# A change to a kernel

A Trainium2 kernel in raw Bass. Each change is traced through the code before it is run; then its result is given, and at the end why.

## The inputs

From the reference program:

~~~python
kernel_name = 'mk_seq_preln_d1_jaxref_r8_d7b363'
_drawn_inputs = setup_inputs
def setup_inputs(seed: int=0):
    np.random.seed(seed)
    _w = jnp.asarray
    def _L0_attn_setup():
        import jax, jax.numpy as jnp
        import numpy as np
        NUM_HEADS = 16
        DIM = 128
        key = jax.random.key(seed)
        kx, kwq, kbq, kwk, kbk = jax.random.split(key, 5)
        B, N, C = (2, 256, DIM)
        s = 1.0 / np.sqrt(C)
        return {'x': jax.random.normal(kx, (B, N, C), dtype=jnp.float32), 'Wq': jax.random.normal(kwq, (C, C), dtype=jnp.float32) * s, 'bq': jax.random.normal(kbq, (C,), dtype=jnp.float32) * 0.01, 'Wk': jax.random.normal(kwk, (C, C), dtype=jnp.float32) * s, 'bk': jax.random.normal(kbk, (C,), dtype=jnp.float32) * 0.01}
    _L0_attn_in = _L0_attn_setup()
    def _L0_ffn_setup():
        import jax, jax.numpy as jnp
        import numpy as np
        D_MODEL = 128
        N_EXPERTS = 8
        TOP_K = 2
        FFN_HIDDEN = 4 * D_MODEL
        key = jax.random.key(seed)
        ks = jax.random.split(key, 6)
        def xavier(k, shape):
            fan_in, fan_out = (shape[-2], shape[-1])
            lim = jnp.sqrt(6.0 / (fan_in + fan_out))
            return jax.random.uniform(k, shape, jnp.float32, -lim, lim)
        x = jax.random.normal(ks[0], (4, 256, D_MODEL), jnp.float32)
        w_gate = xavier(ks[1], (N_EXPERTS, D_MODEL))
        W1 = xavier(ks[2], (N_EXPERTS, D_MODEL, FFN_HIDDEN))
        b1 = jnp.zeros((N_EXPERTS, FFN_HIDDEN), jnp.float32)
        W2 = xavier(ks[3], (N_EXPERTS, FFN_HIDDEN, D_MODEL))
        b2 = jnp.zeros((N_EXPERTS, D_MODEL), jnp.float32)
        return {'x': x, 'w_gate': w_gate, 'W1': W1, 'b1': b1, 'W2': W2, 'b2': b2}
    _L0_ffn_in = _L0_ffn_setup()
    _d = {'L0_attn_x': _L0_attn_in['x'], 'L0_attn_Wq': _L0_attn_in['Wq'], 'L0_attn_bq': _L0_attn_in['bq'], 'L0_attn_Wk': _L0_attn_in['Wk'], 'L0_attn_bk': _L0_attn_in['bk'], 'L0_ffn_w_gate': _L0_ffn_in['w_gate'], 'L0_ffn_W1': _L0_ffn_in['W1'], 'L0_ffn_b1': _L0_ffn_in['b1'], 'L0_ffn_W2': _L0_ffn_in['W2'], 'L0_ffn_b2': _L0_ffn_in['b2']}
    _x0 = _d['L0_attn_x']
    _d['L0_attn_x'] = jax.random.normal(jax.random.fold_in(jax.random.key(seed), 1), (4, 512, 128), dtype=_x0.dtype)
    del _x0
    return _d
def setup_inputs(seed=0):
    import zlib
    import numpy as np
    out = dict(_drawn_inputs(seed))
    spreads = {'L0_ffn_b1': (0.0, 0.1), 'L0_ffn_b2': (0.0, 0.1)}
    factors = {'L0_attn_bq': 37.686, 'L0_attn_bk': 3.684}
    for name, (base, spread) in spreads.items():
        noise = np.random.default_rng([zlib.crc32(name.encode()), seed]).standard_normal(out[name].shape)
        drawn = base * np.exp(spread * noise) if base else spread * noise
        out[name] = jnp.asarray(drawn.astype(out[name].dtype))
    for name, factor in factors.items():
        out[name] = (out[name] * factor).astype(out[name].dtype)
    return out
~~~

## The kernel

This version passes the check below. Parts that the changes do not touch are left out, as marked.

~~~python
from contextlib import ExitStack
import numpy as np
import concourse.bass as bass
from concourse import mybir
ALU = mybir.AluOpType
ACT = mybir.ActivationFunctionType
AX = mybir.AxisListType
F32 = mybir.dt.float32
F16 = mybir.dt.float16
U32 = mybir.dt.uint32
I32 = mybir.dt.int32
P = 128
WSCALE = 64.0
EPS = 1e-5
def preln_attention_moe(nc, x, wq, bq, wk, bk, w_gate, W1, b1, W2, b2, out):
    B, N, C = x.shape
    H, Dh = 16, C // 16
    E, _, F = W1.shape
    T = N // P
    G = H // 4
    HC = F // P
    NB = 15
    SLOTS_B = NB * P
    NQ = 4
# ... lines 25 to 29 left out
    with ExitStack() as ctx:
# ... lines 31 to 36 left out
        xs = [nc.dram_tensor(f"xs{b}", [SLOTS_B, 2 * C], F16, kind="Internal").ap() for b in range(B)]
        ys = [nc.dram_tensor(f"ys{b}", [SLOTS_B, C], F32, kind="Internal").ap() for b in range(B)]
# ... lines 39 to 44 left out
        sel = sb("sel", [P, HC, P], F16)
# ... lines 46 to 57 left out
        bst = wblk_flat[0:36, 0:4 * E * P].bitcast(F32).rearrange("p (n e h) -> p n e h", n=2, e=E)
        bst16 = wblk_flat[0:36, 4 * E * P:6 * E * P].rearrange("p (n e h) -> p n e h", n=2, e=E)
        xt = sb("xt", [P, 3, T, C], F32)
# ... lines 61 to 70 left out
        qT0 = sb("qT0", [P, 2, G, N], F16)
        qT1 = sb("qT1", [P, 2, N], F16)
        kT = sb("kT", [P, G, N], F16)
        kTm = sb("kTm", [P, 2, G, 4, N], F16)
        probs = sb("probs", [P, 4, 2, N], F32)
        avs = sb("avs", [P, 2, N], F32)
        rden = sb("rden", [P, 2, T, 4], F32)
        att = sb("att", [P, T, C], F32)
        x1 = sb("x1", [P, B, T, C], F32)
# ... lines 80 to 86 left out
        wgt = sb("wgt", [P, B, T, 2], F32)
# ... lines 88 to 98 left out
        pos = sb("pos", [P, B, 2, T], U32)
        upto = sb("upto", [P, NB, E], F32)
        exp_f = sb("exp_f", [P, NB], F32)
        exp_i = sb("exp_i", [P, B, NB + 1], I32)
        xg = sb("xg", [P, NB, 2 * C], F16)
# ... lines 104 to 115 left out
        AV = psum("AV", [P, N], F32)
# ... lines 117 to 126 left out
        s_bst = sem("s_bst")
        s_zero = sem("s_zero")
        s_fill = sem("s_fill")
# ... lines 130 to 137 left out
        x_in = [sem(f"x_in{b}") for b in range(B)]
        ln_ve = [sem("ln1_ve"), sem("ln2_ve")]
        ln_rstd = [sem("ln1_rstd"), sem("ln2_rstd")]
        ln_done = [sem("ln1_done"), sem("ln2_done")]
# ... lines 142 to 160 left out
        exp_done = sem("exp_done")
        av_step = sem("av_step")
        av_done = sem("av_done")
        x1_done = sem("x1_done")
# ... lines 165 to 172 left out
        xg_in = [sem(f"xg_in{q}") for q in range(NQ)]
# ... lines 174 to 177 left out
        yev_done = sem("yev_done")
        ys_out = [sem("ys_out0"), sem("ys_out1")]
        gath = sem("gath")
        res_done = sem("res_done")
# ... lines 182 to 195 stand in the diff
            return len(blocks_after(b)) + LAG if b else 0
        def group_of(v):
            return NQ * (v // NB) + v % NB // 4
        def group_len(gq):
            return 4 if gq % NQ < NQ - 1 else NB - 4 * (NQ - 1)
        def group_first(gq):
            return NB * (gq // NQ) + 4 * (gq % NQ)
        def prep_in_att(b):
# ... lines 204 to 284 stand in the diff
            for i in range(steps(b)):
                m_end = min(m_next + sm_count_step(b, i), B * SM_N)
                sm_step[b, i] = [divmod(m, SM_N) for m in range(m_next, m_end)]
                m_next = m_end
        assert m_next == B * SM_N
        block = ctx.enter_context(nc.Block())
        @block.sync
        def _(sp):
            sp.dma_start(xt[:, 0, :, :], x[0].rearrange("(t p) c -> p t c", p=P)).then_inc(x_in[0], 16)
            sp.dma_start(wqk[:, 0:C], wq).then_inc(s_w, 16)
            sp.dma_start(wqk[:, C:2 * C], wk).then_inc(s_w, 16)
            sp.dma_start(bqk[:, 0:C], bq.partition_broadcast(P)).then_inc(s_w, 16)
            sp.dma_start(bqk[:, C:2 * C], bk.partition_broadcast(P)).then_inc(s_w, 16)
            sp.dma_start(w1[:, :, :], W1.rearrange("e d h -> d e h")).then_inc(s_wf[0], 16)
            sp.dma_start(rows[:, :], w_gate).then_inc(s_rows, 16)
            for b in (1, 2):
# ... lines 301 to 312 stand in the diff
                else:
                    sp.wait_ge(exp_done, PAIRS * (b - 1))
                    sp.wait_ge(sm_max, SM_N * (b - 1))
                if b == 0:
                    sp.wait_ge(kT_done, n + 1)
                else:
                    sp.wait_ge(misc_free, misc_no["k", b, n] + 1)
                gs = slice(2 * n, 2 * n + 2)
                for j in range(4):
                    sp.dma_start(kTm[32 * j:32 * j + 32, b % 2, gs, j, :], kT[32 * j:32 * j + 32, gs, :]).then_inc(km_in[n], 16)
            def load_slots(f):
                sp.wait_ge(scat, 16 * 8 * (f + 1))
                if f >= 1:
                    sp.wait_ge(misc_full, misc_no["xg", NQ * f - 1] + 1)
                for q in range(NQ):
                    js = slice(4 * q, min(4 * q + 4, NB))
                    sp.dma_start(xg[:, js, :], xs[f].rearrange("(j p) c -> p j c", p=P)[:, js, :]).then_inc(xg_in[q], 16)
            def fetch_weights(v):
                f, j = v // NB, v % NB
                if v == 0:
                    sp.wait_ge(s_wl, E)
                    sp.wait_ge(s_bl, 2)
                    sp.wait_ge(s_bh, 2)
                if j == 0:
                    sp.wait_ge(ex_done, f + 1)
                if v >= RW:
                    sp.wait_ge(up_full, v - RW + 1)
                e = sp.value_load(exp_i[0:1, f, j:j + 1], min_val=0, max_val=E - 1)
                sp.dma_start(wblk[:, v % RW, :], wpk[:, bass.ds(e, 1), :].rearrange("p a w -> p (a w)")).then_inc(w_in[v % RW], 16)
            def store_slots(gq):
                f, q = gq // NQ, gq % NQ
                sp.wait_ge(yev_done, gq + 1)
                js = slice(4 * q, 4 * q + group_len(gq))
                sp.dma_start(ys[f].rearrange("(j p) c -> p j c", p=P)[:, js, :],
                             ysb[:, gq % 2, 0:group_len(gq), :]).then_inc(ys_out[gq % 2], 16)
            def store_out(b):
                sp.wait_ge(res_done, b + 1)
# ... lines 350 to 355 stand in the diff
                        spread_k(b + 1, n)
                if b == 0:
                    sp.wait_ge(x1_done, G)
                    sp.dma_start(xt[:, 0, :, :], x[3].rearrange("(t p) c -> p t c", p=P)).then_inc(x_in[3], 16)
                if b >= 1:
                    load_slots(b - 1)
                    for v in blocks_after(b)[0:RW]:
                        fetch_weights(v)
                if b >= 2:
                    store_out(b - 2)
# ... lines 366 to 373 stand in the diff
                        store_slots(group_of(v))
            store_out(B - 2)
            store_out(B - 1)
            sp.wait_ge(out_dma, 16 * B)
        @block.gpsimd
        def _(pool):
# ... lines 380 to 384 left out
            def inv_sqrt(b, ln):
                pool.wait_ge(ln_ve[ln], b + 1)
                pool.tensor_tensor(rstd[:, ln, :], ve[:, ln, :], neg_half[:, :], ALU.pow).then_inc(ln_rstd[ln], 1)
            link(pool.memset(ident[:, :], 0.0))
            pool.memset(neg_half[:, :], -0.5).then_inc(s_const, 1)
            pool.affine_select(out=ident[:, :], in_=ident[:, :], compare_op=ALU.not_equal, fill=1.0,
                               base=0, pattern=[[-1, P]], channel_multiplier=1).then_inc(s_const, 1)
# ... lines 392 to 397 stand in the diff
            pool.iota(iota8i[:, :], pattern=[[1, E]], base=0, channel_multiplier=0)
            pool.iota(thr_i[:, :, :], pattern=[[0, E], [P, 4]], base=0, channel_multiplier=0)
            pool.iota(blk_i[:, :, :], pattern=[[1, NB], [0, E]], base=0, channel_multiplier=0).then_inc(s_grid, 1)
            pool.memset(wpk[:, :, 2 * F:WB], 0.0).then_inc(s_wz, 1)
# ... lines 402 to 408 left out
            for r0 in (0, 32):
                pool.affine_select(out=sel[:, :, :], in_=sel[:, :, :], compare_op=ALU.not_equal, fill=1.0,
                                   base=-r0, pattern=[[-1, HC], [0, P]], channel_multiplier=1)
                link(pool.affine_select(out=two[:, :], in_=two[:, :], compare_op=ALU.not_equal, fill=1.0 / WSCALE,
                                        base=-r0, pattern=[[0, P]], channel_multiplier=1))
            pool.memset(xg[:, :, :], 0.0).then_inc(s_zero, 1)
# ... lines 415 to 424 left out
            def rest_bias():
# ... lines 426 to 428 left out
                pool.tensor_tensor(wpk[32:32 + HC, :, 2 * F:WB], bst[32:32 + HC, 0, :, :],
                                   bst16[32:32 + HC, 0, :, :], ALU.subtract).then_inc(s_bl, 1)
                pool.tensor_tensor(b2p[32:33, :, :], bst[32:33, 1, :, :], bst16[32:33, 1, :, :], ALU.subtract).then_inc(s_bl, 1)
# ... lines 432 to 435 left out
            def scatter(b, k):
                r, t = k % 2, k // 2
                if k == 0:
                    pool.wait_ge(pos_done, b + 1)
                    pool.wait_ge(x2lo_done, b + 1)
                    if b == 0:
                        pool.wait_ge(s_fill, 16 * B)
                pool.indirect_dma_start(out=xs[b], out_offset=bass.IndirectOffsetOnAxis(ap=pos[:, b, r, t:t + 1], axis=0),
                                        in_=x2s[:, t, :, :].rearrange("p a c -> p (a c)"), in_offset=None,
                                        bounds_check=SLOTS_B - 1).then_inc(scat, 16)
            def gather(f):
                for par in range(2):
                    pool.wait_ge(ys_out[par], 16 * (NQ // 2) * (f + 1))
# ... lines 449 to 452 left out
                    pool.indirect_dma_start(out=yg[:, t, r, :], out_offset=None, in_=ys[f],
                                            in_offset=bass.IndirectOffsetOnAxis(ap=pos[:, f, r, t:t + 1], axis=0),
                                            bounds_check=SLOTS_B - 1).then_inc(gath, 16)
            def scatter_all(b):
# ... lines 457 to 470 stand in the diff
            lo_part(2, 1)
            scatter_all(0)
            inv_sqrt(3, 0)
            inv_sqrt(1, 1)
# ... lines 475 to 479 left out
            inv_sqrt(2, 1)
# ... lines 481 to 483 left out
            inv_sqrt(3, 1)
# ... lines 485 to 489 left out
        def _(act):
            qv = qkf[:, :, 0:C].rearrange("p t (h d) -> p t h d", d=Dh)
            kv = qkf[:, :, C:2 * C].rearrange("p t (h d) -> p t h d", d=Dh)
            def hi_part(b, n):
                if b == 0:
                    act.wait_ge(qk_done, 2)
                else:
                    act.wait_ge(misc_free, misc_no["pr", b, 1] + 1)
                if b == 0 and n < 4:
                    act.wait_ge(s_aug0, 3)
                if b == 0 and n == 4:
                    act.wait_ge(s_aug_v, 1)
                qb, vb = q_aug[:, b % 2, :, :, :], v_aug[:, b % 2, :, :, :]
                dst, src = [(k_aug[:, :, :, 0:8], kv), (k_aug[:, :, :, 8:16], kv), (qb[:, :, :, 0:8], qv),
                            (qb[:, :, :, 16:24], qv), (vb[:, :, :, 0:8], kv)][n]
                act.activation(dst, src, ACT.Copy).then_inc(aug_hi, 1)
            def first_kT(n):
                act.wait_ge(kT_full, n + 1)
                act.activation(kT[:, 2 * n:2 * n + 2, :].rearrange("p g n -> p (g n)"), SM16[n],
                               ACT.Copy).then_inc(kT_done, 1)
            def take_kT(b, n):
                act.wait_ge(misc_full, misc_no["k", b, n] + 1)
                act.wait_ge(km_in[n], 64 * b)
                act.activation(kT[:, 2 * n:2 * n + 2, :].rearrange("p g n -> p (g n)"), MISC16,
                               ACT.Copy).then_inc(misc_free, 1)
            def take_qr(b, g):
                act.wait_ge(misc_full, misc_no["qr", b, g] + 1)
                act.activation(qT1[:, g % 2, :], MISC16[:, 0:N], ACT.Copy).then_inc(misc_free, 1)
            for n in range(4):
                hi_part(0, n)
            for n in range(2):
                first_kT(n)
            hi_part(0, 4)
            act.wait_ge(misc_full, misc_no["rows",] + 1)
            act.activation(cols[:, :], MISC[:, 0:E], ACT.Copy).then_inc(misc_free, 1)
            take_qr(0, 0)
            def take_xg(gq):
                act.wait_ge(misc_full, misc_no["xg", gq] + 1)
                n = group_len(gq)
                act.activation(xgT[:, gq % 2, 0:n, :, :].rearrange("p j a n -> p (j a n)"), MISC16[:, 0:2 * P * n],
                               ACT.Copy).then_inc(misc_free, 1)
# ... lines 531 to 535 left out
            def take_y(gq):
                act.wait_ge(down_done, group_first(gq) + group_len(gq))
                if gq >= 2:
                    act.wait_ge(ys_out[gq % 2], 16 * (gq // 2))
                n = group_len(gq)
                act.activation(ysb[:, gq % 2, 0:n, :].rearrange("p j c -> p (j c)"), Y[gq % 2][:, 0:P * n],
                               ACT.Copy).then_inc(yev_done, 1)
# ... lines 543 to 545 left out
            def take_x2(b):
                act.wait_ge(misc_full, misc_no["x2", b] + 1)
                act.activation(x2f[:, :], MISC[:, :], ACT.Copy).then_inc(misc_free, 1)
                act.wait_ge(ln_done[1], T * (b + 1))
                if b >= 1:
                    act.wait_ge(scat, 16 * 2 * T * b)
                act.activation(x2s[:, :, 0, :], xn[:, 1, :, :], ACT.Copy).then_inc(x2hi_done, 1)
            def split_w1(e):
                act.wait_ge(s_wf[0], 16)
                act.activation(w1[:, e, :], w1[:, e, :], ACT.Copy, scale=WSCALE).then_inc(s_wfs, 1)
                act.wait_ge(s_wfs, e + 1)
                act.activation(wpk[:, e, 0:F], w1[:, e, :], ACT.Copy).then_inc(s_wh, 1)
            def split_bias(k):
                b1_32, b2_32 = slice(32, 32 + HC), slice(32, 33)
                if k == 0:
                    act.wait_ge(s_bst, 64)
                    act.wait_ge(s_wz, 2)
                    act.activation(bst[b1_32, 0, :, :], bst[b1_32, 0, :, :], ACT.Copy, scale=WSCALE).then_inc(s_wfs, 1)
                if k == 1:
                    act.activation(bst[b2_32, 1, :, :], bst[b2_32, 1, :, :], ACT.Copy, scale=WSCALE).then_inc(s_wfs, 1)
                if k == 2:
                    act.wait_ge(s_wfs, E + 2)
                    act.activation(bst16[b1_32, 0, :, :], bst[b1_32, 0, :, :], ACT.Copy).then_inc(s_b16, 1)
                if k == 3:
                    act.activation(bst16[b2_32, 1, :, :], bst[b2_32, 1, :, :], ACT.Copy).then_inc(s_b16, 1)
                if k == 4:
                    act.activation(wpk[0:HC, :, 2 * F:WB], bst[0:HC, 0, :, :], ACT.Copy, scale=WSCALE).then_inc(s_bh, 1)
                if k == 5:
                    act.activation(b2p[0:1, :, :], bst[0:1, 1, :, :], ACT.Copy, scale=WSCALE).then_inc(s_bh, 1)
            def empty_misc(job):
                if job[0] == "k":
                    take_kT(job[1], job[2])
                if job[0] == "qr":
                    take_qr(job[1], job[2])
                if job[0] == "xg":
# ... lines 581 to 586 stand in the diff
                if n >= 4:
                    act.wait_ge(av_step, (n - 4) // 2 + 1)
# ... lines 589 to 627 stand in the diff
                            take_y(group_of(v))
                for v in todo[steps(b) - LAG - 1:] if b else []:
                    if v + 1 == group_first(group_of(v)) + group_len(group_of(v)):
                        take_y(group_of(v))
            gate_exp(B - 1)
        @block.vector
        def _(dve):
# ... lines 635 to 639 left out
            def ln_moments(ln, src):
                for t in range(T):
                    last = dve.bn_stats(stats[:, ln, t, :], src[:, t, :])
                link(last)
                for t in range(T):
                    last = dve.bn_aggr(mv[:, ln, t, :], stats[:, ln, t, :])
                link(last)
                dve.tensor_scalar(ve[:, ln, :], mv[:, ln, :, 1], EPS, None, ALU.add).then_inc(ln_ve[ln], 1)
            def ln_apply(b, ln, src):
                dve.wait_ge(ln_rstd[ln], b + 1)
                for t in range(T):
                    dve.tensor_scalar(xn[:, ln, t, :], src[:, t, :], mv[:, ln, t, 0:1], rstd[:, ln, t:t + 1],
                                      ALU.subtract, ALU.mult).then_inc(ln_done[ln], 1)
            def first_add_bias(n):
                dve.wait_ge(qk_full, n + 1)
                dve.tensor_tensor(qkf[:, 2 * n:2 * n + 2, :], SM[n][:, :].rearrange("p (t c) -> p t c", t=2),
                                  bqk[:, :].unsqueeze(1).broadcast_to([P, 2, 2 * C]), ALU.add).then_inc(qk_done, 1)
            def add_bias(b, n):
                dve.wait_ge(misc_full, misc_no["pr", b, n] + 1)
                dve.wait_ge(aug_hi, 5 * b)
                dve.wait_ge(aug_lo, 2 * b)
                dve.tensor_tensor(qkf[:, 2 * n:2 * n + 2, :], MISC[:, :].rearrange("p (t c) -> p t c", t=2),
                                  bqk[:, :].unsqueeze(1).broadcast_to([P, 2, 2 * C]), ALU.add).then_inc(misc_free, 1)
# ... lines 663 to 689 left out
            def take_out(b, g):
# ... lines 691 to 694 left out
                dve.tensor_tensor(att[:, :, cols_g].rearrange("p t (j d) -> p t j d", d=Dh),
                                  ot[:, :, :, 0:8],
                                  rden[:, g % 2, :, :].unsqueeze(3).broadcast_to([P, T, 4, Dh]),
                                  ALU.mult).then_inc(misc_free, 1)
                dve.wait_ge(misc_free, misc_no["out", b, g] + 1)
                dve.tensor_tensor(x1[:, b, :, cols_g], xt[:, b % 3, :, cols_g], att[:, :, cols_g],
                                  ALU.add).then_inc(x1_done, 1)
            def per_tile(a, n):
                return a.unsqueeze(2).broadcast_to([P, T, n])
            def top_two(b):
                dve.wait_ge(misc_full, misc_no["lg", b] + 1)
                dve.tensor_copy(lgs[:, :, :], MISC[:, 0:T * E].rearrange("p (t e) -> p t e", e=E)).then_inc(misc_free, 1)
                dve.wait_ge(misc_free, misc_no["lg", b] + 1)
# ... lines 708 to 713 left out
            def choose(b):
                link(dve.tensor_copy(topf[:, :, :], topi[:, :, 0:2]))
                for r in range(2):
                    last = dve.tensor_tensor(pickd[:, r, :, :], iota8[:, :].unsqueeze(1).broadcast_to([P, T, E]),
# ... lines 718 to 723 left out
            def count_blocks(b):
                dve.wait_ge(misc_full, misc_no["rk", b] + 1)
                link(dve.tensor_tensor(over[:, :, :], MISC[:, 128:128 + E].unsqueeze(2).broadcast_to([P, E, 4]),
# ... lines 727 to 732 left out
            def place(b):
                dve.scalar_tensor_tensor(out=pos_e[:, :, :], in0=first[:, :].unsqueeze(1).broadcast_to([P, T, E]),
                                         scalar=float(P), in1=MISC[:, 64:64 + T * E].rearrange("p (t e) -> p t e", e=E),
                                         op0=ALU.mult, op1=ALU.add).then_inc(misc_free, 1)
                dve.wait_ge(misc_free, misc_no["rk", b] + 1)
# ... lines 738 to 742 left out
            def name_blocks(b):
                link(dve.tensor_tensor(upto[:, :, :], nblk[:, 3, E:2 * E].unsqueeze(1).broadcast_to([P, NB, E]),
# ... lines 745 to 753 left out
            def finish(b):
                dve.wait_ge(gath, 16 * 2 * T * (b + 1))
                for t in range(T):
                    last = dve.scalar_tensor_tensor(out=x1[:, b, t, :], in0=yg[:, t, 0, :], scalar=wgt[:, b, t, 0:1],
                                                    in1=x1[:, b, t, :], op0=ALU.mult, op1=ALU.add)
                link(last)
                for t in range(T):
                    last = dve.scalar_tensor_tensor(out=x1[:, b, t, :], in0=yg[:, t, 1, :], scalar=wgt[:, b, t, 1:2],
                                                    in1=x1[:, b, t, :], op0=ALU.mult, op1=ALU.add)
                last.then_inc(res_done, 1)
            def empty_misc(job):
                if job[0] == "x":
                    take_xT(job[1])
                if job[0] == "pr":
                    add_bias(job[1], job[2])
                if job[0] == "q":
                    take_qT(job[1], job[2])
                if job[0] == "out":
                    take_out(job[1], job[2])
                if job[0] == "lg":
                    top_two(job[1])
                if job[0] == "rk":
                    count_blocks(job[1])
                    place(job[1])
# ... lines 778 to 783 stand in the diff
                    dve.wait_ge(x2hi_done, b)
                ln_apply(b, 1, x1[:, b, :, :])
            dve.memset(q_aug[:, 0, :, :, :].rearrange("p t h r -> p (t h r)").bitcast(U32), 0).then_inc(s_aug0, 1)
            dve.memset(k_aug[:, :, :, :].rearrange("p t h r -> p (t h r)").bitcast(U32), 0).then_inc(s_aug0, 1)
            load_moments(0)
            dve.memset(k_aug[:, :, :, 24:25], 1.0).then_inc(s_aug0, 1)
            ln_apply(0, 0, xt[:, 0, :, :])
# ... lines 791 to 801 left out
            dve.wait_ge(s_grid, 1)
            dve.memset(nblk[:, :, :], 0.0)
            dve.tensor_copy(iota8[:, :], iota8i[:, :])
# ... lines 805 to 811 stand in the diff
                    for job in misc_of_slot(b, s):
# ... lines 813 to 824 stand in the diff
                        name_blocks(0)
                    if b == 1 and s == 8 or b >= 2 and s == 3:
# ... lines 827 to 838 stand in the diff
                        row_max(bb, m)
                    for job in misc_of_step(b, i):
                        empty_misc(job)
# ... lines 842 to 851 stand in the diff
            gate_weights(B - 1)
            finish(B - 1)
        @block.tensor
        def _(pe):
            def turn_x(b, dst):
                for t in range(T):
                    pe.wait_ge(ln_done[0], T * b + t + 1)
# ... lines 859 to 909 left out
            def score_pair(b, s, pr):
                g, c = s // 4, s % 4
                n = PAIRS * b + 2 * s + pr
                if n >= 2:
                    pe.wait_ge(exp_done, n - 1)
                if s == 0 and b >= 2:
                    if pr == 0:
                        pe.wait_ge(gelu_done, NB * (b - 1))
                    else:
                        pe.wait_ge(yev_done, NQ * (b - 1))
                if c == 0:
                    pe.wait_ge(misc_free, misc_no["qr", b, g] + 1)
                for k in (2 * pr, 2 * pr + 1):
# ... lines 923 to 938 stand in the diff
                    last = pe.transpose(MISC[:, P * t:P * t + P], avs[:, g % 2, P * t:P * t + P], ident[:, :])
                return last
            def turn_xg(gq):
                q = gq % NQ
                pe.wait_ge(xg_in[q], 16 * (gq // NQ + 1))
                for j in range(group_len(gq)):
                    for a in range(2):
                        last = pe.transpose(MISC16[:, P * (2 * j + a):P * (2 * j + a) + P],
                                            xg[:, 4 * q + j, P * a:P * a + P], ident16[:, :])
                return last
            def turn_x2(b):
                for t in range(T):
                    pe.wait_ge(ln_done[1], T * b + t + 1)
                    last = pe.transpose(MISC[:, P * t:P * t + P], xn[:, 1, t, :], ident[:, :])
                return last
            def logits(b):
                pe.wait_ge(misc_free, misc_no["x2", b] + 1)
# ... lines 956 to 964 left out
            def up(v):
                gq, j = group_of(v), v % NB % 4
                pe.wait_ge(w_in[v % RW], 16 * (v // RW + 1))
                if j == 0:
                    pe.wait_ge(misc_free, misc_no["xg", gq] + 1)
# ... lines 970 to 973 left out
                for c in range(HC):
                    col = dst[:, P * c:P * c + P]
                    pe.matmul(col, wb[:, P * c:P * c + P], xgT[:, gq % 2, j, 0, :], start=False, stop=False)
                    pe.matmul(col, wb[:, P * c:P * c + P], xgT[:, gq % 2, j, 1, :], start=False, stop=False)
                    last = pe.matmul(col, wb[:, F + P * c:F + P * c + P], xgT[:, gq % 2, j, 0, :],
                                     start=False, stop=(c == HC - 1))
                last.then_inc(up_full, 1)
            def down(v):
                gq, j = group_of(v), v % NB % 4
                if v == 0:
                    pe.wait_ge(s_wf[1], 16)
                if j == 0 and gq >= 2:
                    pe.wait_ge(yev_done, gq - 1)
                dst = Y[gq % 2][:, P * j:P * j + P]
# ... lines 988 to 990 left out
                for c in range(HC):
                    last = pe.matmul(dst, hf[:, v % HR, P * c:P * c + P],
                                     w2[:, bass.ds(expert[v], 1), P * c:P * c + P].rearrange("p a n -> p (a n)"),
                                     start=False, stop=(c == HC - 1))
# ... lines 995 to 1004 left out
            def fill_misc(job):
                pe.wait_ge(misc_free, misc_no[job])
                if job[0] == "x":
                    last = turn_x(job[1], MISC)
                if job[0] == "pr":
                    pe.wait_ge(misc_free, misc_no["x", job[1]] + 1)
                    project(2 * job[2], MISC)
                    last = project(2 * job[2] + 1, MISC)
                if job[0] == "k":
                    last = turn_k(job[1], job[2], MISC16)
                if job[0] == "q":
                    last = turn_q(job[1], job[2], MISC16)
                if job[0] == "qr":
                    last = turn_qr(job[1], job[2])
                if job[0] == "out":
                    last = turn_out(job[1], job[2])
                if job[0] == "xg":
                    last = turn_xg(job[1])
                if job[0] == "x2":
                    last = turn_x2(job[1])
                if job[0] == "lg":
                    last = logits(job[1])
                if job[0] == "rk":
                    last = rank_tokens(job[1])
                last.then_inc(misc_full, 1)
            pe.wait_ge(s_const, 3)
            pe.wait_ge(s_aug0, 1)
            for _ in range(WARM):
                pe.matmul(AV[:, :], ident16[:, :], q_aug[:, 0, 0, :, :].rearrange("p h r -> p (h r)"), start=True, stop=True)
# ... lines 1034 to 1042 left out
                turn_q(0, n, ST16[n]).then_inc(qT_full, 1)
            pe.wait_ge(s_rows, 16)
            pe.transpose(MISC[:, 0:E], rows[:, :], ident[0:E, 0:E]).then_inc(misc_full, 1)
            for m in range(0, LEAD, 2):
# ... lines 1047 to 1079 stand in the diff
                for i in range(steps(b)):
                    for v in todo[i:i + 1]:
                        pick_expert(v)
                    sm = sm_step[b, i]
                    for bb, m in sm[0:1]:
                        score_max(bb, m)
                    for v in todo[i:i + 1]:
                        up(v)
                    for job in misc_of_step(b, i):
                        fill_misc(job)
                    for bb, m in sm[1:2]:
                        score_max(bb, m)
# ... lines 1092 to 1096 left out
def kernel(**inputs):
# ... lines 1098 to 1101 left out
    for name in _INS:
        a = np.ascontiguousarray(inputs[name])
        arrays[name] = a
        args.append(nc.dram_tensor(name, a.shape, mybir.dt.from_np(a.dtype), kind="ExternalInput").ap())
    args.append(nc.dram_tensor("out", inputs["L0_attn_x"].shape, F32, kind="ExternalOutput").ap())
# ... lines 1107 to 1109 left out
~~~

## The check

Each version is built for the chip and then run in the instruction-level simulator with its race detector on. The run must end, and the outputs must be finite and agree with the reference within bounds. A version can fail by a data race, a semaphore race, a deadlock, NaN or inf, wrong values, a read of memory that it has not written, or a refusal by the build. The simulator fills memory that was never written with NaN and refuses most reads of bytes that still belong to an earlier tile.

## Change 1, to the kernel above

~~~diff
--- before.py
+++ after.py
@@ -182,14 +182,13 @@
         out_dma = sem("out_dma")
         dve_chain = sem("dve_chain")
         pool_chain = sem("pool_chain")
-        SLOTS = 4 * G + 2
         SM_N = 4 * H
         PAIRS = G * 4 * 2
         LAG = 1
         LEAD = 16
         QR = [-1, 3, 7, 11]
         WARM = 9
-        W_SLOTS = (0, 1, 2, 4, 5, 9, 12, 13)
+        W_SLOTS = (0, 1, 2, 7, 8, 9, 12, 13)
         def blocks_after(b):
             return range(0) if b == 0 else range(NB * (b - 1), NB * (b if b < B - 1 else B))
         def steps(b):
@@ -204,81 +203,62 @@
             return b + 1 if b <= 1 else None
         def prep_in_steps(b):
             return b + 2 if b == 1 else None
+        def slots(b):
+            return range(4 * G if b == 0 else 4 * G + 1)
+        def late_qr(b):
+            return b <= 1
+        IN_SLOT = {
+            0: {1: ("x", 1), 2: ("pr", 1, 0), 3: ("pr", 1, 1), 5: ("k", 1, 0), 6: ("out", 0, 0), 7: ("k", 1, 1),
+                8: ("q", 1, 0), 9: ("q", 1, 1), 10: ("out", 0, 1), 14: ("out", 0, 2)},
+            1: {0: ("x", 2), 1: ("out", 0, 3), 2: ("pr", 2, 0), 3: ("x2", 0), 4: ("lg", 0), 5: ("pr", 2, 1), 6: ("rk", 0),
+                8: ("out", 1, 0), 9: ("k", 2, 0), 10: ("out", 1, 1), 11: ("k", 2, 1), 12: ("q", 2, 0), 13: ("q", 2, 1),
+                14: ("out", 1, 2), 15: ("xg", 0)},
+            2: {6: ("out", 2, 0), 10: ("out", 2, 1), 14: ("out", 2, 2), 15: ("xg", NQ)},
+            3: {6: ("out", 3, 0), 10: ("out", 3, 1), 14: ("out", 3, 2), 15: ("xg", 2 * NQ)},
+        }
+        def qr_of_slot(b, s):
+            if s in QR:
+                return ("qr", b, QR.index(s))
+            if b == 0 and s == 4 * G - 1:
+                return ("qr", 1, 0)
+            return None
         def misc_of_slot(b, s):
-            p = prep_in_att(b)
-            jobs = []
-            if b == 1 and s == 1:
-                jobs.append(("x2", 0))
-            if p is not None and s == 2:
-                jobs.append(("x", p))
-            if s in QR:
-                jobs.append(("qr", b, QR.index(s)))
-            if b == 1 and s == 3:
-                jobs.append(("lg", 0))
-            if p is not None and s in (4, 5):
-                jobs.append(("pr", p, s - 4))
-            if b == 1 and s == 6:
-                jobs.append(("rk", 0))
-            if s == 6:
-                jobs.append(("out", b, 0))
-            if p is not None and s in (8, 9):
-                jobs.append(("k", p, s - 8))
-            if s == 10:
-                jobs.append(("out", b, 1))
-            if p is not None and s in (10, 12):
-                jobs.append(("q", p, (s - 10) // 2))
-            if s == 14:
-                jobs.append(("out", b, 2))
-            if b >= 1 and s == 15:
-                jobs.append(("xg", NQ * (b - 1)))
-            if s == 17:
-                jobs.append(("out", b, 3))
-            if b == 0 and s == 17:
-                jobs.append(("qr", 1, 0))
-            return jobs
+            job, qr = IN_SLOT[b].get(s), qr_of_slot(b, s)
+            return [j for j in ((job, qr) if late_qr(b) else (qr, job)) if j is not None]
         def misc_of_step(b, i):
-            p = prep_in_steps(b)
             todo = blocks_after(b)
-            jobs = []
-            if p is not None and i == 0:
-                jobs.append(("x", p))
-            if i == 2:
-                jobs.append(("x2", b))
-            if i == 3:
-                jobs.append(("lg", b))
-            if p is not None and i in (4, 6):
-                jobs.append(("pr", p, (i - 4) // 2))
-            if i == 5:
-                jobs.append(("rk", b))
+            jobs = {0: [("out", b, 3)], 2: [("x2", b)], 3: [("lg", b)], 4: [("rk", b)]}.get(i, [])
             for v in todo[i:i + 1]:
                 gq = group_of(v)
                 if v == group_first(gq) + 1 and v - 1 + group_len(gq) in todo:
-                    jobs.append(("xg", gq + 1))
-            if p is not None and i in (8, 10):
-                jobs.append(("k", p, (i - 8) // 2))
-            if p is not None and i in (11, 12):
-                jobs.append(("q", p, i - 11))
+                    jobs = jobs + [("xg", gq + 1)]
+            p = prep_in_steps(b)
+            if p is not None:
+                jobs = jobs + {6: [("x", p)], 7: [("pr", p, 0)], 8: [("pr", p, 1)], 10: [("k", p, 0)], 11: [("k", p, 1)],
+                               12: [("q", p, 0)], 13: [("q", p, 1)]}.get(i, [])
             if b + 1 < B and i == NB:
-                jobs.append(("qr", b + 1, 0))
+                jobs = jobs + [("qr", b + 1, 0)]
             return jobs
         misc_order = [("rows",), ("qr", 0, 0)]
         for b in range(B):
-            for s in range(SLOTS):
+            for s in slots(b):
                 misc_order += misc_of_slot(b, s)
             for i in range(steps(b)):
                 misc_order += misc_of_step(b, i)
         misc_no = {job: n for n, job in enumerate(misc_order)}
         def sm_count_slot(b, s):
             if b == 0:
-                return 4
+                return 5 if s < 4 else 4
             if b == 1:
-                return 0 if s in (10, 11) else 4
+                return 4 if s < 12 else 0
+            if b == 2:
+                return 3 if s < 4 * G else 0
             return 2
         def sm_count_step(b, i):
             return 2 if i < NB and b < B - 1 else 0
         sm_slot, sm_step, m_next = {}, {}, LEAD
         for b in range(B):
-            for s in range(SLOTS):
+            for s in slots(b):
                 m_end = min(m_next + sm_count_slot(b, s), B * SM_N)
                 sm_slot[b, s] = [divmod(m, SM_N) for m in range(m_next, m_end)]
                 m_next = m_end
@@ -301,12 +281,6 @@
                 sp.dma_start(xt[:, b, :, :], x[b].rearrange("(t p) c -> p t c", p=P)).then_inc(x_in[b], 16)
             sp.dma_start(w2[:, :, :].rearrange("p e (c d) -> p e c d", c=HC),
                          W2.rearrange("e (c p) d -> p e c d", p=P)).then_inc(s_wf[1], 16)
-            for r0 in (0, 32):
-                sp.dma_start(bst[r0:r0 + HC, 0, :, :], b1.rearrange("e (c h) -> c e h", h=P)).then_inc(s_bst, 16)
-                sp.dma_start(bst[r0:r0 + 1, 1, :, :], b2.unsqueeze(0)).then_inc(s_bst, 16)
-            sp.wait_ge(s_zero, 1)
-            for b in range(B):
-                sp.dma_start(xs[b].rearrange("(j p) c -> p j c", p=P), xg[:, :, :]).then_inc(s_fill, 16)
             def spread_k(b, n):
                 if b <= 1:
                     sp.wait_ge(s_kTm, b + 1)
@@ -350,6 +324,12 @@
                 sp.dma_start(out[b].rearrange("(t p) c -> p t c", p=P), x1[:, b, :, :]).then_inc(out_dma, 16)
             for n in range(2):
                 spread_k(0, n)
+            for r0 in (0, 32):
+                sp.dma_start(bst[r0:r0 + HC, 0, :, :], b1.rearrange("e (c h) -> c e h", h=P)).then_inc(s_bst, 16)
+                sp.dma_start(bst[r0:r0 + 1, 1, :, :], b2.unsqueeze(0)).then_inc(s_bst, 16)
+            sp.wait_ge(s_zero, 1)
+            for b in range(B):
+                sp.dma_start(xs[b].rearrange("(j p) c -> p j c", p=P), xg[:, :, :]).then_inc(s_fill, 16)
             for b in range(B):
                 if b <= 1:
                     for n in range(2):
@@ -366,8 +346,8 @@
                 for i, v in enumerate(blocks_after(b)):
                     if v + RW in blocks_after(b):
                         fetch_weights(v + RW)
-                    if prep_in_steps(b) is not None and i in (8, 10):
-                        spread_k(prep_in_steps(b), (i - 8) // 2)
+                    if prep_in_steps(b) is not None and i in (10, 11):
+                        spread_k(prep_in_steps(b), i - 10)
                     if b == B - 1 and v == NB * (B - 2) + 8:
                         load_slots(B - 1)
                     if v + 1 == group_first(group_of(v)) + group_len(group_of(v)):
@@ -392,6 +372,7 @@
             pool.wait_ge(s_const, 2)
             pool.tensor_copy(ident16[:, :], ident[:, :]).then_inc(s_const, 1)
             inv_sqrt(0, 0)
+            pool.wait_ge(ln_done[0], T)
             pool.memset(kTm[:, 0, :, :, :], 0.0).then_inc(s_kTm, 1)
             link(pool.memset(v_aug[:, :, :, :, :].rearrange("p a t h r -> p (a t h r)"), 0.0))
             pool.memset(v_aug[:, :, :, :, :].rearrange("p a t h r -> p (a t h) r")[:, :, 8:9], 1.0).then_inc(s_aug_v, 1)
@@ -457,14 +438,14 @@
                 for k in range(2 * T):
                     scatter(b, k)
             inv_sqrt(1, 0)
-            for i in range(5):
+            for i in range(3):
                 rest_w1(i)
             lo_part(1, 0)
             lo_part(1, 1)
-            for i in range(5, E):
+            for i in range(3, E):
                 rest_w1(i)
+            inv_sqrt(2, 0)
             inv_sqrt(0, 1)
-            inv_sqrt(2, 0)
             rest_x2(0)
             rest_bias()
             lo_part(2, 0)
@@ -581,6 +562,9 @@
                     take_xg(job[1])
                 if job[0] == "x2":
                     take_x2(job[1])
+            def take_av(gg):
+                act.wait_ge(av_step, 4 * (gg + 1))
+                act.activation(avs[:, gg % 2, :], AV[:, :], ACT.Copy).then_inc(av_done, 1)
             def weights(b, s, pr):
                 n = PAIRS * b + 2 * s + pr
                 act.wait_ge(st_full, n + 1)
@@ -589,39 +573,37 @@
                 act.activation(probs[:, n % 4, :, :], ST[:, n % 2, :, :], ACT.Exp, scale=SCALE).then_inc(exp_done, 1)
             for b in range(B):
                 todo = blocks_after(b)
-                for s in range(SLOTS):
-                    early = b >= 1 and s in QR
+                for s in slots(b):
+                    early = not late_qr(b) and s in QR
                     if s < 4 * G:
                         weights(b, s, 0)
                     if early:
-                        empty_misc(("qr", b, QR.index(s)))
+                        empty_misc(qr_of_slot(b, s))
                     if s < 4 * G:
                         weights(b, s, 1)
                     for job in misc_of_slot(b, s):
                         if not (early and job[0] == "qr"):
                             empty_misc(job)
-                    if prep_in_att(b) is not None and s in (6, 7, 8):
-                        for n in ((0, 1), (2, 3), (4,))[s - 6]:
-                            hi_part(prep_in_att(b), n)
+                    if b == 0 and s in (4, 5, 6) or b == 1 and s in (6, 7, 8):
+                        for n in ((0, 1), (2, 3), (4,))[s - 4 - 2 * b]:
+                            hi_part(b + 1, n)
                     if b == 0 and s in W_SLOTS:
                         split_w1(W_SLOTS.index(s))
                     if b == 0 and s >= 14:
                         split_bias(s - 14)
-                    if b == 1 and s in (2, 4):
-                        split_bias(3 + s // 2)
+                    if b == 1 and s in (0, 1, 2, 4):
+                        split_bias((0, 1, 2, 4).index(s) + 2)
                     if b == 1 and s == 6 or b >= 2 and s == 1:
                         gate_exp(b - 1)
-                    if s % 4 == 0 and s >= 4:
-                        g = s // 4 - 1
-                        act.wait_ge(av_step, 4 * (G * b + g + 1))
-                        act.activation(avs[:, g % 2, :], AV[:, :], ACT.Copy).then_inc(av_done, 1)
+                    if s % 4 == 0 and (s >= 4 or b == 1):
+                        take_av(G * b + s // 4 - 1)
                 for i in range(steps(b)):
                     for v in todo[i:i + 1]:
                         gelu(v)
                     for job in misc_of_step(b, i):
                         empty_misc(job)
-                    if prep_in_steps(b) is not None and i in (7, 8, 9):
-                        for n in ((0, 1), (2, 3), (4,))[i - 7]:
+                    if prep_in_steps(b) is not None and i in (9, 10, 11):
+                        for n in ((0, 1), (2, 3), (4,))[i - 9]:
                             hi_part(prep_in_steps(b), n)
                     for v in todo[i - LAG - 1:i - LAG] if i > LAG else []:
                         if v + 1 == group_first(group_of(v)) + group_len(group_of(v)):
@@ -778,6 +760,9 @@
             def load_moments(b):
                 dve.wait_ge(x_in[b], 16)
                 ln_moments(0, xt[:, b % 3, :, :])
+            def second_moments(b):
+                dve.wait_ge(x1_done, G * (b + 1))
+                ln_moments(1, x1[:, b, :, :])
             def apply_second(b):
                 if b >= 1:
                     dve.wait_ge(x2lo_done, b)
@@ -805,7 +790,7 @@
             dve.tensor_copy(thr[:, :, :], thr_i[:, :, :])
             link(dve.tensor_copy(blk[:, :, :], blk_i[:, :, :]))
             for b in range(B):
-                for s in range(SLOTS):
+                for s in slots(b):
                     sm = sm_slot[b, s]
                     for bb, m in sm[0:2]:
                         row_max(bb, m)
@@ -813,12 +798,17 @@
                         empty_misc(job)
                     for bb, m in sm[2:]:
                         row_max(bb, m)
-                    if b == 1 and s == 0:
+                    if b == 0 and s == 0:
+                        load_moments(1)
+                        ln_apply(1, 0, xt[:, 1, :, :])
+                    if b == 0 and s == 13:
+                        load_moments(2)
+                    if b == 0 and s == 14:
+                        ln_apply(2, 0, xt[:, 2, :, :])
+                    if b == 1 and s == 1:
+                        second_moments(0)
+                    if b == 1 and s == 2:
                         apply_second(0)
-                    if prep_in_att(b) is not None and s == 0:
-                        load_moments(b + 1)
-                    if prep_in_att(b) is not None and s == 1:
-                        ln_apply(b + 1, 0, xt[:, (b + 1) % 3, :, :])
                     if b == 1 and s == 4:
                         choose(0)
                     if b == 1 and s == 7:
@@ -827,12 +817,10 @@
                         gate_weights(b - 1)
                     if b >= 2 and s == 8:
                         finish(b - 2)
-                    if b == 1 and s == 16:
+                    if b == 1 and s == 14:
                         load_moments(3)
-                    if b == 1 and s == 17:
+                    if b == 1 and s == 15:
                         ln_apply(3, 0, xt[:, 0, :, :])
-                dve.wait_ge(x1_done, G * (b + 1))
-                ln_moments(1, x1[:, b, :, :])
                 for i in range(steps(b)):
                     sm = sm_step[b, i]
                     for bb, m in sm[0:1]:
@@ -842,10 +830,12 @@
                     for bb, m in sm[1:]:
                         row_max(bb, m)
                     if i == 0:
+                        second_moments(b)
+                    if i == 1:
                         apply_second(b)
                     if i == 3:
                         choose(b)
-                    if i == 6:
+                    if i == 5:
                         name_blocks(b)
                     if b == B - 1 and i == NB + 12:
                         finish(B - 2)
@@ -923,16 +913,16 @@
                     mm = pe.matmul(ST[:, n % 2, k % 2, :], kTm[:, b % 2, g, k, P * c:P * c + P], qT1[:, g % 2, :],
                                    start=True, stop=True)
                 mm.then_inc(st_full, 1)
-            def values(b, s, pr):
+            def values(u):
+                b, s = divmod(u, 4 * G)
                 g, c = s // 4, s % 4
-                if pr == 0 and c == 0 and G * b + g >= 1:
-                    pe.wait_ge(av_done, G * b + g)
-                pe.wait_ge(exp_done, PAIRS * b + 2 * s + pr + 1)
-                for j in (2 * pr, 2 * pr + 1):
+                if c == 0 and u >= 4:
+                    pe.wait_ge(av_done, u // 4)
+                pe.wait_ge(exp_done, 2 * u + 2)
+                for j in range(4):
                     last = pe.matmul(AV[32 * j:32 * j + 32, :], v_aug[:, b % 2, c, 4 * g + j, :],
-                                     probs[:, (2 * s + pr) % 4, j % 2, :], start=(c == 0), stop=(c == T - 1))
-                if pr == 1:
-                    last.then_inc(av_step, 1)
+                                     probs[:, (2 * u + j // 2) % 4, j % 2, :], start=(c == 0), stop=(c == T - 1))
+                last.then_inc(av_step, 1)
             def turn_out(b, g):
                 pe.wait_ge(av_done, G * b + g + 1)
                 for t in range(T):
@@ -1047,33 +1037,29 @@
                 first_score_max(m)
             fill_misc(("qr", 0, 0))
             for b in range(B):
-                for s in range(SLOTS):
-                    early = b >= 1 and s in QR
-                    late = b == 0 and s in QR
+                for s in slots(b):
                     sm = sm_slot[b, s]
                     for bb, m in sm[0:1]:
                         score_max(bb, m)
-                    if early:
-                        fill_misc(("qr", b, QR.index(s)))
+                    if not late_qr(b) and s in QR:
+                        fill_misc(qr_of_slot(b, s))
                     if s < 4 * G:
                         score_pair(b, s, 0)
                     for bb, m in sm[1:2]:
                         score_max(bb, m)
                     if s < 4 * G:
                         score_pair(b, s, 1)
-                    for job in misc_of_slot(b, s):
-                        if not (s in QR and job[0] == "qr"):
-                            fill_misc(job)
                     for bb, m in sm[2:3]:
                         score_max(bb, m)
-                    if 1 <= s <= 4 * G:
-                        values(b, s - 1, 0)
-                    for bb, m in sm[3:4]:
+                    for job in misc_of_slot(b, s):
+                        if job[0] != "qr":
+                            fill_misc(job)
+                    if s >= 1 or b == 1:
+                        values(4 * G * b + s - 1)
+                    for bb, m in sm[3:]:
                         score_max(bb, m)
-                    if 1 <= s <= 4 * G:
-                        values(b, s - 1, 1)
-                    if late:
-                        fill_misc(("qr", b, QR.index(s)))
+                    if late_qr(b) and qr_of_slot(b, s) is not None:
+                        fill_misc(qr_of_slot(b, s))
                 todo = blocks_after(b)
                 if b >= 1:
                     pe.wait_ge(exp_done, PAIRS * (b + 1))
~~~

### Trace

1. The diff, hunk by hunk.
- Constants: `SLOTS` goes; `W_SLOTS` becomes (0,1,2,7,8,9,12,13).
- Schedule helpers: `slots(b)` gives 16 slots for b=0 and 17 otherwise. `IN_SLOT`, `qr_of_slot`, `misc_of_slot` and `misc_of_step` re-time the MISC jobs. `sm_count_slot` changes for b=0, 1 and 2, which alters `sm_slot`.
- sync: the `bst` loads and the `xs` fill move behind `spread_k(0, n)`; `spread_k(3)` moves to i = 10, 11.
- gpsimd: a wait `ln_done[0], T` before the `kTm` memset; a 3/5 split of `rest_w1`; `inv_sqrt(2, 0)` ahead of `inv_sqrt(0, 1)`.
- scalar: `take_av`, new slots for `hi_part` and `split_bias`, `late_qr`.
- vector: `second_moments`, with the layer norm and block naming re-timed.
- tensor: `values(u)` merges two halves and carries u=15 into batch 1; `score_max` and the MISC fills are reordered.

2. Does the fill order on PE equal `misc_order`? For b<=1 the order is (job, qr), and PE fills the non-qr job first and `qr_of_slot` last. For b>=2 it is (qr, job); qr falls at 3, 7, 11 and jobs at 6, 10, 14, 15, with qr filled early. ("qr",1,0) is at (0,15), ("qr",2,0) at step (1,15), ("qr",3,0) at step (2,15). `steps(1)` = 15+1 = 16, so i=15 exists. The orders match.

3. `values(u)`: b=0 issues u=0..14 for s=1..15. b=1 issues 16+s-1 = 15..31. b=2 issues 32..47, b=3 48..63. Each u increments `av_step` once, and `take_av(gg)` waits 4(gg+1): at b=1, s=0, gg = 4+0-1 = 3 and the wait is 16, met by u=15 in that slot. Overwriting AV at c=0 needs `av_done` >= u//4: for u=16 that is 4, given by `take_av(3)`, issued in slot 0 while u=16 is in slot 1. `probs` slots (2u + j//2)%4 are guarded by `exp_done` 2u+2. ("out",0,3) at (1,1) waits `av_done` 4. These close.

4. gpsimd: the new wait needs T increments from `ln_apply(0, 0, ...)`, which needs `ln_rstd[0]` >= 1, issued by `inv_sqrt(0, 0)` just before it. No cycle. `inv_sqrt(2, 0)` needs `load_moments(2)` at (0,13); ahead of it on Pool stand `rest_w1(3..7)`, fed by `split_w1` up to slot 13, and ACT does not depend on the vector wait at (0,14). Closed as far as the printed lines go; the `rest_w1` body is left out.

5. Moved loads on sync: `s_bst` 64 comes from four transfers before the b loop, and the first reader is `split_bias(0)` at (0,14). `split_bias` takes k=0,1 at slots 14, 15 and k=2..5 at b=1 slots 0,1,2,4; all six run. `s_fill` still comes before the first scatter's `pool.wait_ge(s_fill, 16 * B)`. Closed.

6. Batch 1 preparation: "x" at 1, "pr" at 2, 3, `hi_part(1, ...)` at 4, 5, 6, "k" at 5 and 7, "q" at 8 and 9. Each producer comes before its consumer: `hi_part` n=0,1 (both `k_aug`) is in slot 4, ahead of the k fill in slot 5.

7. The score-max counts, with `m_next` = `LEAD` = 16 and `SM_N` = 64.
- b=0: slots 0..3 give 5 each, so 36; slots 4..15 give 4 each. m=64, the first of batch 1, comes after 28 more, so at s=11. q(1,0) and q(1,1) were filled at 8 and 9. By the end of s=14 m=80, so the 16 entries for ("qr",1,0) exist. After s=15 m=84.
- b=1: `return 4 if s < 12 else 0`. Slots 0..10 give 44, so m=128, exactly the end of batch 1. Slot 11 still gives 4: m=128..131, and `divmod(m, SM_N)` is (2,0)..(2,3).
- So `sm_slot[1, 11]` holds batch 2. Later totals: 132+30=162, 162+48=210, 240, then capped at 256, so `assert m_next == B * SM_N` holds and does not expose this.

8. Are batch 2's operands ready at (1,11)? `IN_SLOT[1]` has 9: ("k",2,0), 11: ("k",2,1), 12: ("q",2,0), 13: ("q",2,1). Score maxima need transposed queries in `qT0`, which `take_qT` copies from a "q" job; `qT1` takes only the "qr" jobs. Both q jobs of batch 2 come after slot 11. In the earlier version slots 10 and 11 had no score maxima, batch 2 began at s=12, and q(2,0) sat at s=10, so its operand preceded it.

9. Following PE at (1,11): `for bb, m in sm[0:1]: score_max(bb, m)` issues `score_max(2, 0)` first. Its operand is produced by `fill_misc(("q", 2, 0))`, issued by this same PE stream in slot 12. A wait on the consumer of that job (`misc_free` at `misc_no["q",2,0]+1`, or an equivalent) cannot be met, because PE stops before filling it. DVE's `take_qT` waits on `misc_full` from that fill. ACT and sync cannot supply it. The body of `score_max` is left out, so the wait is not printed; without it, the matmul would use batch 0's queries left in `qT0[:, 0]` and give stale maxima. A kernel ordered wholly by semaphores, with `misc_no` values used for each similar operand (`misc_no["qr", b, g] + 1` in `score_pair`), makes the wait much more likely.

10. Could K alone hold it? `spread_k(2, 0)` waits `misc_free` for k(2,0), filled in slot 9, then `exp_done` 32 and `sm_max` 64, all met. So keys for the first groups arrive; the query side is what is missing. The m entries of batch 2 begin with group 0, and even another order would need q(2,0) or q(2,1), neither yet filled.

11. Remaining places: the b=2 slots reach m=192 at s=9, so batch 3 starts at s=10, with its k and q made in steps 10..13 of b=1. ("qr",2,1) at s=3 needs 32 maxima and has 34+9 = 43 before it. These hold. `second_moments(0)` at (1,1) waits `x1_done` 4, met by ("out",0,3) emptied in that slot just before.

12. Weighing: the schedule places `score_max(2, 0..3)` one slot ahead of the query transpose, on one in-order stream, on every schedule. The likely end is that PE waits for a job it has yet to fill, and DVE and ACT then starve. A race or wrong values is the lesser possibility, should the unprinted wait be absent. A deadlock is forecast.

Verdict before the run: it deadlocks (chance of passing: 7 in 100).

### Result

The version deadlocked.

~~~text
DeadlockException: Deadlock detected!
simulate(): machine quiescent with 22 timeline(s) still parked — deadlock:
  core 0 I-107: parked on SemWait { wait: SyncWait { sync_type: semaphore, id: 127, ant_name: Some("misc_free"), wait_mode: sem_ge_imm, wait_value: Some(29), wait_reg: None }, receive_overhead_ns: 0 }
  core 0 I-1320: parked on SemWait { wait: SyncWait { sync_type: semaphore, id: 120, ant_name: Some("ln1_ve"), wait_mode: sem_ge_imm, wait_value: Some(4), wait_reg: None }, receive_overhead_ns: 35 }
  core 0 I-1806: parked on SemWait { wait: SyncWait { sync_type: semaphore, id: 145, ant_name: Some("st_full"), wait_mode: sem_ge_imm, wait_value: Some(55), wait_reg: None }, receive_overhead_ns: 4 }
  core 0 I-2808: parked on SemWait { wait: SyncWait { sync_type: semaphore, id: 143, ant_name: Some("sm_full"), wait_mode: sem_ge_imm, wait_value: Some(129), wait_reg: None }, receive_overhead_ns: 7 }
[cut]
~~~

## Trying a fix

Steps 7 to 9 found it: DVE awaits `sm_full` 129, the never-issued `score_max(2, 0)`; `st_full` 55 places PE before `score_pair(1, 11, 0)`; `misc_free` 29 is ("k",2,1)+1. The message is cut. Pausing slots 11 and 12 puts the first ("q",2,0) ahead while keeping later maxima.

~~~diff
--- before.py
+++ after.py
@@ -251,5 +251,5 @@
                 return 5 if s < 4 else 4
             if b == 1:
-                return 4 if s < 12 else 0
+                return 0 if s in (11, 12) else 4
             if b == 2:
                 return 3 if s < 4 * G else 0
~~~

Slots 0 to 10 end batch 1 at 128; slots 13 to 16 reach 144, after ("q",2,0). Later ends are 174, 222, 252, then 256, so the assertion holds. ("qr",2,3) has its maxima well before slot 11; merely ending at slot 10 would leave exactly 192 there. Extra maxima beside ("q",2,1) and ("xg",0) add ordering risk, and the stop may have hidden a later race. Passing looks likelier than not. Chance of passing: 73 in 100.

The patched version passed the check.

The run confirms that a pause in slots 11 and 12 cures the deadlock, though no chip ran the patched version. It gives up the maxima of slot 11 and the change's maxima-free slots 13 to 16 of batch 1, which now carry sixteen for batch 2. The rest of the new timetable stands, and its hunks were not tested one by one. The code shows no other batch whose maxima precede its "q" fills; in the patched version the first three maxima of batch 2 still come before ("q", 2, 1) in slot 13. The pause also puts ("k", 2, 1) of slot 11 ahead of them, and that ("q", 2, 0) is the fill they lacked rests on the left-out body of `score_max`.

## Why change 1 failed

The rule comes from the code: PE issues its stream in order, so a score maximum that needs a batch's transposed operands cannot precede the PE fills that make them.

Before the change, `return 0 if s in (10, 11) else 4` brought the count to 128 after slot 9, and ("q", 2, 0) was filled in slot 10, so batch 2's first maxima came in slot 12. The change moved that fill to slot 12 but let the count run through slot 11.

The cycle consists of semaphore waits on in-order streams, so a chip would hang too (not run).

The trace in hindsight. The forecast was right, and steps 7 to 9 decided it. One detail is off: step 10 lists the waits of `spread_k(2, 0)` in the wrong order, since the code waits for `exp_done` and `sm_max` before `misc_free`; its conclusion stands. Step 9 rested on the left-out body of `score_max` for PE's wait, and said so; step 8's use of `qT0` and `take_qT` is likewise unprinted. The result settles that PE stops rather than reading stale queries: `sm_full` stays below 129 and `st_full` below 55. The printed part does not show which semaphore PE waits on. Step 11's count of 43 and its start of batch 3 in slot 10 belong to the failing schedule; in the patched version the count is 55, and batch 3 starts in slot 6.

To carry over. When a change re-times per-slot work counts and the jobs that feed them, sum the counts to find the slot in which each batch begins and each later operand is first read, and check that the fill of each operand comes before its first use on the same in-order queue; an assertion on the grand total, capped at the end, does not show this.
